# A change to a kernel

A Trainium2 kernel in raw Bass. Each change is traced through the code before it is run; then its result is given, and at the end why.

## The inputs

From the reference program:

~~~python
kernel_name = 'mk_recurrent_d1_jaxref_r8_9545c3'
~~~

The reference program's inputs, by name, type and shape:

~~~text
L0_attn_qkv: float32 [2, 1024, 256]
L0_attn_in_proj: float32 [768, 256]
L0_attn_in_proj_bias: float32 [768]
L0_attn_out_w: float32 [256, 256]
L0_attn_out_b: float32 [256]
L0_attn_alibi_slopes: float32 [16]
L0_ffn_w_norm: float32 [256]
L0_ffn_w_router: float32 [256, 32]
L0_ffn_w_gate: float32 [32, 256, 176]
L0_ffn_w_up: float32 [32, 256, 176]
L0_ffn_w_down: float32 [32, 176, 256]
L0_ffn_sw_gate: float32 [256, 704]
L0_ffn_sw_up: float32 [256, 704]
L0_ffn_sw_down: float32 [704, 256]
L0_ffn_w_shared_gate: float32 [256, 1]
~~~

## The kernel

This version passes the check below. Parts that the changes do not touch are left out, as marked.

~~~python
from contextlib import ExitStack
import concourse.bass as bass
from concourse import mybir
F32 = mybir.dt.float32
F32R = mybir.dt.float32r
BF16 = mybir.dt.bfloat16
I32 = mybir.dt.int32
U32 = mybir.dt.uint32
ALU = mybir.AluOpType
ACT = mybir.ActivationFunctionType
AX_X = mybir.AxisListType.X
P = 128
B, S, D = 2, 1024, 256
T = B * S
NT = T // P
NQ = S // P
KC = D // P
H = 16
DH = D // H
E, TOPK, F, CAP = 32, 4, 176, 128
FE = F // 2
# ... lines 22 to 30 left out
UNITS = B * H
SLOTS = 4
# ... lines 33 to 37 left out
O_BANK, AUX = 5, 6
TR, SA, GU, SB, DN = range(5)
# ... lines 40 to 44 left out
    return QK1 + j if b else QK0 + j + (j >= 4)
def step_tile(s):
    return NQ - 1 - s
AHEAD = 2 * NQ
P1_BANK = [0, 2, 0, 2, 0, 1, 0, 2]
P2_BANK = [4, 4, 4, 4, 3, 3, 3, 3]
P2_LATE = [4, 0, 4, 0, 3, 0, 3, 0]
# ... lines 52 to 57 stand in the diff
    order = []
    while any(queues.values()):
        c = min((c for c in queues if queues[c]), key=lambda c: (filled[c], -c))
        s, _ = queues[c].pop(0)
        filled[c] += 2 if c >= step_tile(s) else 1
        order.append((s, c))
    return order
def build(nc, x, in_proj, in_b, out_w, out_b, slopes, w_norm, w_router, w_gate, w_up, w_down,
          sw_gate, sw_up, sw_down, w_sg, out):
    ctx = ExitStack()
    with ctx:
        def sb(name, shape, dt=F32):
            return ctx.enter_context(nc.sbuf_tensor(name, shape, dt))
        def sem(name):
            return ctx.enter_context(nc.semaphore(name))
        def dram(name, shape, dt=F32):
            return nc.dram_tensor(name, shape, dt, kind="Internal").ap()
        xf_rows = dram("xf_rows", (T, D + E))
        moe_rows = dram("moe_rows", (T + CAP, D))
        q_parts = dram("q_parts", (3, B * D, S), BF16)
        k_parts = dram("k_parts", (3, B * D, S), BF16)
        q_alibi = dram("q_alibi", (UNITS, 15, S), BF16)
        k_alibi = dram("k_alibi", (UNITS, 15, S), BF16)
        att_rows = dram("att_rows", (B * D, S))
        XN = sb("XN", [P, NT, D])
# ... lines 83 to 85 left out
        XNT = sb("XNT", [P, KC, T])
        XFT = sb("XFT", [P, KC, T])
        SH = XNT[:, :, :].rearrange("p a (t d) -> p (a t) d", d=D)
        ATTS = stf.rearrange("p (a b s) -> p a b s", b=B, a=KC)
        VS = sb("VS", [P, UNITS, NQ * DH])
        PB = sb("PB", [P, 2, 36 * P])
        pbf = PB[:, :, :].rearrange("p a n -> p (a n)")
        OH = pbf[:, 0:1024].bitcast(BF16).rearrange("p (t k e) -> p t k e", t=NT, k=TOPK)
        PROD = pbf[:, 3072:4096].bitcast(BF16).rearrange("p (t k e) -> p t k e", t=NT, k=TOPK)
# ... lines 95 to 100 stand in the diff
        WU = [sb(f"WU{r}", [P, KC, F]) for r in range(SLOTS)]
        WDS = sb("WDS", [P, SLOTS, 2, D])
        WD = [WDS[0:FE, r] for r in range(SLOTS)]
        PLACE = WDS[:, :, :, :].rearrange("p r a d -> p (r a d)").bitcast(BF16)\
            .rearrange("p (h n c) -> p h n c", h=2, c=CAP)
        SWGH = sb("SWGH", [P, KC, FS], F32R)
        SWUH = sb("SWUH", [P, KC, FS], F32R)
# ... lines 108 to 126 left out
        vsb = VS[0:H, :, :].rearrange("p u n -> p (u n)").bitcast(BF16).rearrange("p (a s) -> p a s", s=S)
# ... lines 128 to 152 left out
        UL = sb("UL", [P, UNITS])
# ... lines 154 to 169 left out
        HE = sb("HE", [FE, 2, CAP])
# ... lines 171 to 174 left out
        BPART = HE[0:1, :, :].rearrange("p a n -> p (a n)").bitcast(BF16)
# ... lines 176 to 187 left out
        PSB = ctx.enter_context(nc.psum_tensor("PSB", [P, 8, 512], F32))
        psf = PSB[:, :, :].rearrange("p a n -> p (a n)")
# ... lines 190 to 233 left out
        exp1_done = sem("exp1_done")
        p2_ready = sem("p2_ready")
        exp2_done = sem("exp2_done")
        clamp_done = sem("clamp_done")
        pv_done = sem("pv_done")
        v_ready = sem("v_ready")
        o_evacuated = sem("o_evacuated")
# ... lines 241 to 249 left out
        shared_out = sem("shared_out")
        tanh_ready = sem("tanh_ready")
        silu_chain = sem("silu_chain")
        silu_done = sem("silu_done")
        block_ready = sem("block_ready")
        scale_ready = sem("scale_ready")
        idx_ready = sem("idx_ready")
        xe_loaded = [sem(f"xe_loaded{r}") for r in range(2)]
        xet_ready = sem("xet_ready")
        ye_ready = sem("ye_ready")
# ... lines 260 to 266 stand in the diff
        fin_product = sem("fin_product")
        fin_mm = sem("fin_mm")
        fin_z = sem("fin_z")
        fin_e = sem("fin_e")
        fin_out = sem("fin_out")
        stored = sem("stored")
        def bank(n):
            return PSB[:, n % 8, :]
        class Link:
            def __init__(self, eng, semaphore):
                self.eng, self.semaphore, self.n = eng, semaphore, 0
            def __call__(self, ins):
                self.n += 1
                ins.then_inc(self.semaphore, 1)
                self.eng.wait_ge(self.semaphore, self.n)
        def values_of(g):
            b, t = 2 * g // NQ, 2 * g % NQ
            return VS[:, b * H:(b + 1) * H, DH * t:DH * (t + 2)].rearrange("p h (a d) -> p a h d", a=2)
        def products_of(n):
            return bank(n).rearrange("p (a h d) -> p a h d", a=2, d=DH)
        def hold(eng, semaphore, count):
            eng.wait_ge(semaphore, count)
            eng.sem_inc(held, 1)
        def unit(it, k, per=1, add=0):
            return it * (SLOTS * per) + (per * k + add)
        def turn(it, k, n, per=1, add=0):
            return it * (SLOTS // n * per) + (per * (k // n) + add)
        def aux(it, k, a):
            n = AUX_TASKS * k + a
            return n % 2, it * (SLOTS * AUX_TASKS // 2) + n // 2
        def silu_index(k, task):
            return 10 * (k // SLOTS) + 3 * (k % SLOTS) + (0 if k % SLOTS == 3 else {SA: 0, GU: 1, SB: 2}[task])
        def silu(it, k, task):
            return it * 10 + silu_index(k, task)
        def aux_done(it, k, task):
            if task == TR:
                return xet_ready, unit(it, k, 1, 1)
            if task == DN:
                return ye_ready, unit(it, k, 1, 1)
# ... lines 306 to 318 stand in the diff
        def is_last(it, k):
            return isinstance(it, int) and unit(it, k) == UNITS - 1
        block = ctx.enter_context(nc.Block())
        @block.sync
        def _(sp):
            x_t = x.rearrange("b (t p) d -> p (b t) d", p=P)
            for g in range(4):
                sp.dma_start(XN[:, 4 * g:4 * g + 4, :], x_t[:, 4 * g:4 * g + 4, :]).then_inc(x_loaded[g], 16)
# ... lines 327 to 362 left out
            sp.dma_start(moe_rows[0:T].rearrange("(t p) d -> p t d", p=P), XN[:, :, :]).then_inc(moe_started, 16)
            sp.dma_start(moe_rows[T:T + CAP], XN[:, 0, :]).then_inc(moe_started, 16)
# ... lines 365 to 395 left out
            def load_expert(u, slot):
                sp.dma_start(WG[slot][:, :, :], w_gate[bass.ds(u, 1)].rearrange("o (a p) f -> p (o a) f", p=P))\
                    .then_inc(expert_loaded[slot], 16)
                sp.dma_start(WU[slot][:, :, :], w_up[bass.ds(u, 1)].rearrange("o (a p) f -> p (o a) f", p=P))\
                    .then_inc(expert_loaded[slot], 16)
                sp.dma_start(WD[slot][:, :, :], w_down[bass.ds(u, 1)].rearrange("o (a p) d -> p (o a) d", p=FE))\
                    .then_inc(expert_loaded[slot], 16)
# ... lines 403 to 411 left out
            load_keys(DH, 1, 1)
            for n in range(12, 16):
                store_parts(n)
            for u in (2, 3):
                load_stack(u * DH, u, u)
            sp.wait_ge(sw_split, 2 * SLOTS)
# ... lines 418 to 434 stand in the diff
                    store_shift(it, k + 1)
                if isinstance(it, int) and k == UNITS - 2:
                    sp.wait_ge(p2_ready, (UNITS - 2) * NQ)
# ... lines 438 to 443 stand in the diff
                        sp.wait_ge(o_stored[r], 64 * (UNITS // SLOTS + 1))
                    load_attended(1)
            def store_shift(it, k):
                hold(sp, c_turned, unit(it, k, 1, 1))
                rows = QS[k % SLOTS]
                for a in range(3):
                    sp.dma_start(rows[SHIFT + a:SHIFT + a + 1, :].rearrange("o (t q) -> o t q", q=P),
                                 CT[NQ * a:NQ * a + NQ, :]).then_inc(c_rows_ready, 16)
            def store_heads(it, k):
                hold(sp, o_evacuated, unit(it, k, 1, 1))
                rows = att_rows[bass.ds(unit(it, k, DH), DH), :].rearrange("d (t q) -> d t q", q=P)
                for c in range(4):
                    sp.dma_start(rows[:, c:NQ - c:NQ - 1 - 2 * c, :], OEV[32 * c:32 * c + DH, k % SLOTS, :, :])\
                        .then_inc(o_stored[k % SLOTS], 16)
            def load_attended(b):
                rows = att_rows[b * D:(b + 1) * D].rearrange("(a p) t -> p a t", p=P)
# ... lines 460 to 472 stand in the diff
            def begin(n):
                if n >= 8:
                    pe.wait_ge(pro_free[n % 8], n // 8)
                return bank(n)
            pe.wait_ge(w_loaded, 32)
            pe.wait_ge(mask_ready, 5)
# ... lines 479 to 494 left out
            transpose_rows(XN0, XN, xn_ready)
# ... lines 496 to 543 left out
            def add_bias(o, first):
                return pe.matmul(o.rearrange("p (a d) -> p a d", a=2), ONEB[0:BROWS, :],
                                 B3[:, first:first + D].unsqueeze(1).broadcast_to([BROWS, 2, D]),
                                 start=False, stop=True, skip_group_check=True)
            pe.wait_ge(bias_ready, 1)
            for g in range(8):
# ... lines 550 to 556 left out
                add_bias(o, 0).then_inc(pro_ready[(V0 + g) % 8], 1)
# ... lines 558 to 572 left out
            def pass1(it, k, s):
# ... lines 574 to 579 left out
                if k > 0 or used > 0:
                    pe.wait_ge(exp1_done, unit(it, k, NQ, used))
# ... lines 582 to 592 left out
            def pass2(it, k, s, ahead):
# ... lines 594 to 598 left out
                if s == 4 and ahead:
                    pe.wait_ge(exp1_done, unit(it, k, NQ, AHEAD + 4))
                if ahead or (s == 0 and not is_last(it, k)):
                    pe.wait_ge(exp2_done, unit(it, k, NQ, s))
                else:
                    pe.wait_ge(exp1_done, UNITS * NQ)
# ... lines 605 to 614 left out
            def values(it, k, batch):
                par = k % 2
                if batch == 0:
                    pe.wait_ge(o_evacuated, unit(it, k))
                    pe.wait_ge(v_ready, unit(it, k, 1, 1))
                    pe.wait_ge(c_turned, unit(it, k, 1, 2) if exists(it, k + 1) else UNITS)
                pe.wait_ge(clamp_done, unit(it, k, NQ, VALUE_BATCH[batch][-1] + 1))
                for s, c in value_order(batch):
                    j, far = step_tile(s), NQ - 1 - c
                    probs = PB[:, par, prob_offset(s):prob_offset(s) + (s + 1) * P].rearrange("p (t q) -> p t q", q=P)
                    o = PSB[32 * c:32 * c + 32, O_BANK, 0:2 * P].rearrange("p (t q) -> p t q", q=P)
# ... lines 626 to 633 left out
            def aux_begin(it, k, task):
                if task >= 2:
                    pe.wait_ge(*aux_done(it, k, task - 2))
                elif k >= 1:
                    pe.wait_ge(*aux_done(it, k - 1, task + AUX_TASKS - 2))
                b, _ = aux(it, k, task)
                return PSB[:, AUX + b, :], aux_ready[b]
            def c_transpose(it, k):
                pe.wait_ge(c_parts_ready, unit(it, k, 1, 1))
                if k >= 2:
                    pe.wait_ge(c_turned, unit(it, k))
                    pe.wait_ge(o_evacuated, unit(it, k, 1, -1))
                pe.transpose(PSB[0:3 * NQ, O_BANK, C_COL:C_COL + P // 2].bitcast(BF16),
                             C3[:, :, :].rearrange("p a t -> p (a t)"), IDB[:, :]).then_inc(c_flipped, 1)
            def expert_transpose(it, k, o, ready):
                pe.wait_ge(xe_loaded[k % 2], turn(it, k, 2, 16, 16))
                for c in range(KC):
                    ins = pe.transpose(o[:, c * P:(c + 1) * P], XE[:, k % 2, c * P:(c + 1) * P], IDF[:, :])
                ins.then_inc(ready, 1)
            def expert_up(it, k, part):
                slot = k % SLOTS
                b, _ = aux(it, k, GU)
                o, ready = PSB[:, AUX + b, :], aux_ready[b]
                if part == 0:
                    aux_begin(it, k, GU)
# ... lines 659 to 661 left out
                for f in range(2):
                    for c in range(KC):
                        ins = pe.matmul(o[0:FE, (2 * part + f) * P:(2 * part + f + 1) * P],
                                        w[:, c, f * FE:(f + 1) * FE], XET[:, c, :],
# ... lines 666 to 668 left out
            def expert_down(it, k, o, ready):
                slot = k % SLOTS
                pe.wait_ge(silu_done, silu(it, k, GU) + 1)
                for f in range(2):
                    ins = pe.matmul(o[:, 0:D], HE[:, f, :], WD[slot][:, f, :], start=(f == 0), stop=(f == 1))
                ins.then_inc(ready, 1)
            def shared(it, k, task, part):
                slot, which = k % SLOTS, 0 if task == SA else 1
                b, _ = aux(it, k, task)
                o, ready = PSB[:, AUX + b, :], aux_ready[b]
                if part == 0:
                    aux_begin(it, k, task)
# ... lines 681 to 693 left out
                                            stop=(c == KC - 1 and w is left))
                else:
                    if which == 0 and part == 0:
                        pe.wait_ge(silu_done, silu(it, k, GU))
                    for ch in range(3 * part, 3 * part + 3):
                        m = FSZ[ch]
                        ins = pe.matmul(o[:, 0:D], HS[0:m, ch, which * P:(which + 1) * P], SWD[0:m, ch, :],
# ... lines 701 to 728 stand in the diff
                    if exists(it, k):
# ... lines 730 to 751 stand in the diff
            def task(n):
                act.wait_ge(pro_ready[n % 8], n // 8 + 1)
                return bank(n)
            def evacuate(n, dst, src):
                act.activation(dst, src, ACT.Copy).then_inc(pro_free[n % 8], 1)
            act.wait_ge(stat_ready, 1)
            act.activation(NRM[:, 1, :], NRM[:, 0, :], ACT.Sqrt).then_inc(sqrt_ready, 1)
# ... lines 759 to 773 left out
            evacuate_rows(XF0, XFT)
# ... lines 775 to 811 left out
            def exp1(it, k, s):
                i, par = step_tile(s), k % 2
                base = P1_BANK[s] * 512
                sc = psf[:, base:base + (i + 1) * P]
                act.wait_ge(max_ready, unit(it, k, NQ, s + 1))
                if s == 0 and k >= 2:
                    act.wait_ge(c_parts_ready, unit(it, k, 1, -1))
                act.activation(sc, sc, ACT.Exp, bias=NEGM[:, par, i:i + 1],
                               accum_out=LSUM[:, par, i:i + 1]).then_inc(exp1_done, 1)
# ... lines 821 to 827 left out
            def exp_seed(it, k):
                act.wait_ge(seed_ready, unit(it, k, 1, 1))
                act.activation(LEX[:, :], LNS[:, :], ACT.Exp).then_inc(seed_exp, 1)
            def aux_task(it, k, a):
                b, before = aux(it, k, a)
                act.wait_ge(aux_ready[b], before + 1)
                return PSB[:, AUX + b, :]
            def tanh_gate(it, k, task_, rows):
                z = silu_index(k, task_)
                o = aux_task(it, k, task_)
                if z >= 2:
                    act.wait_ge(silu_done, silu(it, k, task_) - 1)
                act.activation(ET[0:rows, z % 2, :], o[0:rows, 0:BLK], ACT.Tanh, scale=0.5)\
                    .then_inc(tanh_ready, 1)
            def shared(it, k, task_):
                which = 0 if task_ == SA else 1
                slot = k % SLOTS
                if slot < 3:
                    tanh_gate(it, k, task_, FSZ[2 * slot + which])
                else:
                    o = aux_task(it, k, task_)
                    t = turn(it, k, SLOTS, 2, which)
# ... lines 850 to 860 stand in the diff
                if k >= 1:
                    act.wait_ge(ye_free, unit(it, k))
# ... lines 863 to 883 stand in the diff
                        exp1(it, k + 2, s)
            phases(act, phase)
            for g in range(NT // 2):
                if g < NT // 2 - 1:
                    act.wait_ge(moe_loaded[g], 16)
                else:
                    act.wait_ge(fin_z, 1)
                e = XFT[:, :, :].rearrange("p c n -> p (c n)")[:, 512 * g:512 * (g + 1)]
                act.activation(e, XN[:, 2 * g:2 * g + 2, :].rearrange("p a d -> p (a d)"), ACT.Tanh, scale=0.5).then_inc(fin_e, 1)
        @block.vector
        def _(dve):
            link = Link(dve, dve_self)
            def root(stats, n):
# ... lines 897 to 900 left out
                link(dve.tensor_scalar(stats[:, 3, :], stats[:, 4, :], -0.5, 1.5, ALU.mult, ALU.add))
                link(dve.tensor_tensor(stats[:, 5, :], stats[:, 3, :], stats[:, 2, :], ALU.mult))
            for t in range(NT):
                dve.wait_ge(x_loaded[t // 4], 16)
                ins = dve.bn_stats(BNS[:, t, :], XN[:, t, :])
# ... lines 906 to 915 left out
            dve.tensor_scalar(NRM[:, 0, :], MV[:, :, 1], LN_EPS, None, ALU.add).then_inc(stat_ready, 1)
# ... lines 917 to 919 left out
            dve.tensor_scalar(NR2[:, 0, :], NR2[:, 3, :], RMS_EPS, None, ALU.add).then_inc(stat_ready, 1)
# ... lines 921 to 934 left out
            for t in range(NT):
                dve.tensor_scalar(XN[:, t, :], XN[:, t, :], MV[:, t, 0:1], NRM[:, 5, t:t + 1],
# ... lines 937 to 946 left out
            for t in range(NT):
                dve.scalar_tensor_tensor(out=XF[:, t, :], in0=XN[:, t, :], scalar=NR2[:, 5, t:t + 1],
# ... lines 949 to 971 left out
            link(dve.tensor_tensor(PROD[:, :, 0:2, :], OH[:, :, 0:2, :], OH[:, :, 2:4, :], ALU.add))
            dve.tensor_tensor(MB[:, :, :], PROD[:, :, 0, :], PROD[:, :, 1, :], ALU.add).then_inc(onehot_ready, 1)
# ... lines 974 to 983 left out
            link(dve.tensor_reduce(PK[:, :, :], PROD, AX_X, ALU.add))
# ... lines 985 to 994 left out
            link(dve.tensor_reduce(ZS[:, :], LE[:, :, :], AX_X, ALU.add))
# ... lines 996 to 998 left out
            link(dve.tensor_scalar(SG[:, :], SGE[:, :], 0.5, 0.5, ALU.mult, ALU.add))
            def finish_table():
# ... lines 1001 to 1004 left out
                link(dve.scalar_tensor_tensor(out=TOK[:, :], in0=DUMP[:, :], scalar=float(P), in1=o[:, 0:E],
                                              op0=ALU.mult, op1=ALU.add))
                dve.tensor_scalar(table[:, :, 0], TOK[:, :], -1.0, 0.0, ALU.add, ALU.max).then_inc(pro_free[POS0 % 8], 1)
                link(dve.tensor_scalar(DUMP[:, :], TOK[:, :], 0.0, IOP[:, 1:2], ALU.is_equal, ALU.mult))
                link(dve.tensor_tensor(DUMP[:, :], DUMP[:, :], TOK[:, :], ALU.add))
                dve.tensor_scalar(table[:, :, 1], DUMP[:, :], -1.0, None, ALU.add).then_inc(table_ready, 1)
# ... lines 1011 to 1031 left out
            dve.tensor_reduce(TS[:, :, :], XNT[:, :, :].rearrange("p c (b t) -> p c b t", b=B), AX_X, ALU.add)\
# ... lines 1033 to 1038 left out
            def row_max(it, k, s):
                i, par = step_tile(s), k % 2
                base = P1_BANK[s] * 512
                dve.wait_ge(p1_ready, unit(it, k, NQ, s + 1))
                if s == 0 and k >= 2:
                    dve.wait_ge(c_parts_ready, unit(it, k, 1, -1))
                dve.tensor_reduce(NEGM[:, par, i:i + 1], psf[:, base:base + (i + 1) * P], AX_X, ALU.max,
                                  negate=True).then_inc(max_ready, 1)
# ... lines 1047 to 1050 left out
            def turn_shift(it, k):
                dve.wait_ge(c_flipped, unit(it, k, 1, 1))
                if k >= 1:
                    dve.wait_ge(c_rows_ready, unit(it, k, 48))
                dve.tensor_copy(CT[:, :], PSB[0:3 * NQ, O_BANK, C_COL:C_COL + P // 2].bitcast(BF16))\
                    .then_inc(c_turned, 1)
            def silu_up(it, k, task_, dst, rows):
                b, _ = aux(it, k, task_)
                z = silu_index(k, task_)
                n = silu(it, k, task_)
                psum = PSB[0:rows, AUX + b, :]
                if not (isinstance(n, int) and n == 0):
                    dve.wait_ge(silu_done, n)
                dve.wait_ge(tanh_ready, n + 1)
                dve.scalar_tensor_tensor(out=RT[0:rows, :], in0=ET[0:rows, z % 2, :], scalar=1.0,
                                         in1=psum[:, 0:BLK], op0=ALU.add, op1=ALU.mult).then_inc(silu_chain, 1)
                dve.wait_ge(silu_chain, n + 1)
                dve.scalar_tensor_tensor(out=dst, in0=RT[0:rows, :], scalar=0.5, in1=psum[:, BLK:2 * BLK],
                                         op0=ALU.mult, op1=ALU.mult).then_inc(silu_done, 1)
            def shared(it, k, task_):
                slot = k % SLOTS
                if slot == 3:
                    return
                ch = 2 * slot + (0 if task_ == SA else 1)
                if ch == 0 and k >= SLOTS:
                    b, before = aux(it, k - 1, SB)
                    dve.wait_ge(aux_ready[b], before + 1)
                silu_up(it, k, task_, HS[0:FSZ[ch], ch, :], FSZ[ch])
            def evacuate_heads(it, k):
                slot = k % SLOTS
                dve.wait_ge(pv_done, unit(it, k, 2, 2))
                dve.wait_ge(o_stored[slot], turn(it, k, SLOTS, 64, 64))
                u = unit(it, k)
# ... lines 1084 to 1136 stand in the diff
            link(pool.memset(IDF[:, :], 0.0))
            link(pool.memset(IDB[:, :], 0.0))
            link(pool.memset(MQ[:, :], 0.0))
            link(pool.memset(MK[:, :], 0.0))
            link(pool.memset(ONEB[:, :], 1.0))
            link(pool.memset(LT[:, :], 1.0))
            link(pool.memset(B3[:, :], 0.0))
# ... lines 1144 to 1172 left out
            pool.iota(IOP[:, 1:2], [[0, 1]], base=T + 1, channel_multiplier=1,
# ... lines 1174 to 1183 left out
            def chain(it, k):
# ... lines 1185 to 1188 left out
                hold(pool, exp1_done, unit(it, k, NQ, NQ))
                pool.tensor_scalar(LNS[:, :], lsum.bitcast(I32), LN_SLOPE, LN_BASE, ALU.mult, ALU.add)\
# ... lines 1191 to 1194 left out
                pool.tensor_tensor(cc, NEGM[:, par, :], LNS[:, :], ALU.add).then_inc(c_chain, 1)
# ... lines 1196 to 1198 left out
                pool.tensor_scalar(t, t, -1.0, None, ALU.add).then_inc(c_chain, 1)
                hold(pool, c_chain, unit(it, k, 11, 3))
                pool.tensor_scalar(a, t, -1 / 3, 0.5, ALU.mult, ALU.add).then_inc(c_chain, 1)
# ... lines 1202 to 1204 left out
                pool.tensor_scalar(a, a, -1.0, None, ALU.add).then_inc(c_chain, 1)
# ... lines 1206 to 1208 left out
                pool.tensor_tensor(cc, cc, a, ALU.add).then_inc(c_chain, 1)
# ... lines 1210 to 1216 left out
                pool.tensor_tensor(C3[:, 2, :], t, C3[:, 1, :], ALU.subtract).then_inc(c_parts_ready, 1)
            pool.wait_ge(sw_loaded, 16 * 10)
            for places, high, left in ((WG, SWGH, SWGL), (WU, SWUH, SWUL)):
                for r in range(SLOTS):
                    a, f0 = r // 2, r % 2 * (FS // 2)
                    w = places[r][:, :, :].rearrange("p a f -> p (a f)")
                    h = high[:, a, f0:f0 + FS // 2]
# ... lines 1224 to 1230 stand in the diff
                return tile[:, start:start + n] if isinstance(start, int) else tile[:, bass.ds(start, n)]
            def prepare_values(it, k):
                par = k % 2
                if k >= 2:
                    hold(pool, pv_done, unit(it, k, 2, -2))
                vflat = VS[:, :, :].rearrange("p u n -> p (u n)")
                pool.tensor_copy(VH[:, par, :, 0:DH],
                                 sbuf_cols(vflat, unit(it, k, NQ * DH), NQ * DH)
                                 .rearrange("p (t d) -> p t d", d=DH)).then_inc(v_ready, 1)
            def gather(it, k):
                slot, par = k % SLOTS, k % 2
                pool.tensor_copy(IDX[:, slot, :], sbuf_cols(TABS, unit(it, k, 2), 2)).then_inc(idx_ready, 1)
                hold(pool, idx_ready, unit(it, k, 1, 1))
                if k >= 2:
                    hold(pool, xet_ready, unit(it, k, 1, -1))
                pool.indirect_dma_start(
                    out=XE[:, par, :], out_offset=None, in_=xf_rows,
                    in_offset=bass.IndirectOffsetOnAxis(ap=IDX[:, slot, 0:1].bitcast(U32), axis=0),
                    bounds_check=T - 1, oob_is_err=False).then_inc(xe_loaded[par], 16)
            def copy_block(it, k):
                c0 = turn(it, k, SLOTS, BLK)
                src = XFT[:, :, c0:c0 + BLK] if isinstance(c0, int) else XFT[:, :, bass.ds(c0, BLK)]
                pool.tensor_copy(XFH[:, :, :], src).then_inc(block_ready, 1)
                hold(pool, block_ready, turn(it, k, SLOTS, 2, 1))
                pool.tensor_tensor(XFL[:, :, :], src, XFH[:, :, :].bitcast(F32), ALU.subtract).then_inc(block_ready, 1)
            def copy_scales(it, k):
                if k >= SLOTS:
                    hold(pool, *aux_done(it, k - 1, SB))
                pool.tensor_copy(SGB[:, :], sbuf_cols(SG, turn(it, k, SLOTS, 2), 2)).then_inc(scale_ready, 1)
            def add_shared(it, k):
                g = turn(it, k, SLOTS, 1, -1)
                hold(pool, moe_added, unit(it, k, 16))
                tiles = SH[:, 2 * g:2 * g + 2, :] if isinstance(it, int) else SH[:, bass.ds(turn(it, k, SLOTS, 2, -2), 2), :]
                rows = moe_rows[bass.ds(turn(it, k, SLOTS, BLK, -BLK), BLK), :].rearrange("(t p) d -> p t d", p=P)
                pool.dma_start(rows, tiles, accum_op=ALU.add).then_inc(shared_added, 16)
            def scatter(it, k):
                slot, par = k % SLOTS, k % 2
                hold(pool, ye_ready, unit(it, k, 1, 1))
                if k >= 1:
                    hold(pool, moe_added, unit(it, k, 16))
                if k % SLOTS == 0 and k >= SLOTS:
                    hold(pool, shared_added, turn(it, k, SLOTS, 16))
                pool.sem_inc(ye_free, 1)
                pool.indirect_dma_start(
# ... lines 1275 to 1281 stand in the diff
            pool.wait_ge(split_stored[3], 64)
# ... lines 1283 to 1311 stand in the diff
def kernel(**inputs):
    import numpy as _np
    import concourse.bacc as _bacc
    from concourse import mybir as _mybir
    from concourse.bass_utils import run_bass_kernel_spmd as _run
    nc = _bacc.Bacc("TRN2", target_bir_lowering=False, num_devices=1)
# ... lines 1318 to 1326 left out
~~~

## The check

Each version is built for the chip and then run in the instruction-level simulator with its race detector on. The run must end, and the outputs must be finite and agree with the reference within bounds. A version can fail by a data race, a semaphore race, a deadlock, NaN or inf, wrong values, a read of memory that it has not written, or a refusal by the build. The simulator fills memory that was never written with NaN and refuses most reads of bytes that still belong to an earlier tile.

## Change 1, to the kernel above

~~~diff
--- before.py
+++ after.py
@@ -52,6 +52,8 @@
 def prob_offset(s):
     return s * (s + 1) // 2 * P
 VALUE_BATCH = (range(0, 7), range(7, 8))
+LEAD = 2
+PROJECT_BANK = [6, 7, 1, 2, 0, 3, 4, 5]
 def value_order(batch):
     queues = {c: [(s, c) for s in VALUE_BATCH[batch] if step_tile(s) <= NQ - 1 - c] for c in range(4)}
     filled = {c: 0 for c in queues}
@@ -95,6 +97,8 @@
         IDS = pbf[:, 1024:3072].bitcast(BF16).rearrange("p (t k w e) -> p t k w e", t=NT, k=TOPK, w=2)
         INW = pbf[:, 0:1536].rearrange("p (a d) -> p a d", a=6)
         OW = pbf[:, 1536:2048].rearrange("p (a d) -> p a d", a=2)
+        xagain = VS[:, :, :].rearrange("p u n -> p (u n)")
+        X = xagain.rearrange("p (t d) -> p t d", d=D)
         QS = [STACKS[:, r, :] for r in range(SLOTS)]
         KS = [STACKS[:, SLOTS + r, :] for r in range(SLOTS)]
         WG = [sb(f"WG{r}", [P, KC, F]) for r in range(SLOTS)]
@@ -260,7 +264,7 @@
         moe_added = sem("moe_added")
         ye_free = sem("ye_free")
         att_loaded = [sem(f"att_loaded{b}") for b in range(B)]
-        out_seeded = sem("out_seeded")
+        x_again = sem("x_again")
         shared_added = sem("shared_added")
         moe_loaded = [sem(f"moe_loaded{g}") for g in range(NT // 2)]
         fin_gate = sem("fin_gate")
@@ -306,13 +310,13 @@
             if task != GU and k % SLOTS == 3:
                 return shared_out, turn(it, k, SLOTS, 2, 1 if task == SA else 2)
             return silu_done, silu(it, k, task) + 1
-        def phases(eng, phase, peel=2):
-            for k in range(peel):
+        def phases(eng, phase, first=2, turns=UNITS // SLOTS - 1):
+            for k in range(-LEAD, first):
                 phase(0, k)
-            with eng.Fori(0, UNITS // SLOTS - 1) as it:
-                for k in range(peel, peel + SLOTS):
+            with eng.Fori(0, turns) as it:
+                for k in range(first, first + SLOTS):
                     phase(it, k)
-            for k in range(peel + UNITS - SLOTS, UNITS + 1):
+            for k in range(first + SLOTS * turns, UNITS + 1):
                 phase(0, k)
         def exists(it, k):
             return not isinstance(it, int) or 0 <= k < UNITS
@@ -418,17 +422,17 @@
             sp.wait_ge(place_free, 4)
             for u in range(4):
                 load_expert(u, u)
-            sp.dma_start(out.rearrange("b t d -> (b t) d"), x.rearrange("b t d -> (b t) d")).then_inc(out_seeded, 16)
             for r in range(RING):
                 sp.wait_ge(split_stored[r], 16 * len(range(r, 16, RING)))
             def phase(it, k):
                 if k >= 1 and exists(it, k + 3):
                     hold(sp, p2_ready, unit(it, k, NQ))
                     load_stack(unit(it, k, DH, 3 * DH), unit(it, k, 1, 3), (k + 3) % SLOTS)
-                if exists(it, k - 1) and exists(it, k + 3):
-                    bank_, before = aux(it, k - 1, DN)
+                w = k + LEAD
+                if exists(it, w - 1) and exists(it, w + 3):
+                    bank_, before = aux(it, w - 1, DN)
                     hold(sp, aux_ready[bank_], before + 1)
-                    load_expert(unit(it, k, 1, 3), (k + 3) % SLOTS)
+                    load_expert(unit(it, w, 1, 3), (w + 3) % SLOTS)
                 if exists(it, k - 1):
                     store_heads(it, k - 1)
                 if exists(it, k + 1):
@@ -438,6 +442,14 @@
                     for r in range(SLOTS):
                         sp.wait_ge(o_stored[r], 64 * (H // SLOTS + 1))
                     load_attended(0)
+                    sp.wait_ge(v_ready, UNITS)
+                    sp.dma_start(X, x_t).then_inc(x_again, 16)
+                if isinstance(it, int) and k == UNITS - 1:
+                    sp.wait_ge(moe_added, 16 * UNITS)
+                    sp.wait_ge(shared_added, 16 * (UNITS // SLOTS - 1))
+                    moe_t = moe_rows[0:T].rearrange("(t p) d -> p t d", p=P)
+                    for g in range(NT // 2):
+                        sp.dma_start(XN[:, 2 * g:2 * g + 2, :], moe_t[:, 2 * g:2 * g + 2, :]).then_inc(moe_loaded[g], 16)
                 if isinstance(it, int) and k == UNITS:
                     sp.wait_ge(p2_ready, UNITS * NQ)
                     for r in range(SLOTS):
@@ -460,13 +472,11 @@
                 sp.dma_start(ATTS[:, :, b, :], rows).then_inc(att_loaded[b], 16)
             for r in range(SLOTS):
                 sp.sem_inc(o_stored[r], 64)
-            store_shift(0, 0)
-            phases(sp, phase, 1)
-            sp.wait_ge(moe_added, 16 * UNITS)
-            sp.wait_ge(shared_added, 16 * (UNITS // SLOTS - 1))
-            moe_t = moe_rows[0:T].rearrange("(t p) d -> p t d", p=P)
+            phases(sp, phase, 1, UNITS // SLOTS - 2)
+            out_t = out.rearrange("b (t p) d -> p (b t) d", p=P)
             for g in range(NT // 2):
-                sp.dma_start(XN[:, 2 * g:2 * g + 2, :], moe_t[:, 2 * g:2 * g + 2, :]).then_inc(moe_loaded[g], 16)
+                sp.wait_ge(fin_out, g + 1)
+                sp.dma_start(out_t[:, 2 * g:2 * g + 2, :], X[:, 2 * g:2 * g + 2, :]).then_inc(stored, 16)
             sp.wait_ge(stored, 16 * (NT // 2))
         @block.tensor
         def _(pe):
@@ -701,28 +711,26 @@
                                         start=(ch == 0), stop=(ch == NF - 1))
                 if part:
                     ins.then_inc(ready, 1)
-            for u in range(2):
-                for s in range(NQ):
-                    pass1(0, u, s)
-            c_transpose(0, 0)
             def project(g):
                 if g == 0:
+                    pe.wait_ge(ye_ready, UNITS)
+                    pe.wait_ge(shared_out, 2 * (UNITS // SLOTS))
+                    pe.wait_ge(exp1_done, UNITS * NQ)
+                if g == NT // 4:
                     pe.wait_ge(exp2_done, UNITS * NQ)
+                    pe.wait_ge(o_evacuated, UNITS)
                 if 2 * g % NQ == 0:
                     pe.wait_ge(att_loaded[2 * g // NQ], 16)
-                if g == O_BANK:
-                    pe.wait_ge(o_evacuated, UNITS)
-                if g == AUX:
-                    pe.wait_ge(ye_ready, UNITS)
-                    pe.wait_ge(shared_out, 2 * (UNITS // SLOTS))
+                o = PSB[:, PROJECT_BANK[g], :]
                 for a in range(2):
                     t = 2 * g + a
                     b, tb = t // NQ, t % NQ
                     for c in range(KC):
-                        pe.matmul(PSB[:, g, a * D:(a + 1) * D], ATTS[:, c, b, tb * P:(tb + 1) * P],
+                        pe.matmul(o[:, a * D:(a + 1) * D], ATTS[:, c, b, tb * P:(tb + 1) * P],
                                   OWT[:, c, :], start=(c == 0 and a == 0), stop=False, skip_group_check=True)
-                add_bias(PSB[:, g, :], D).then_inc(fin_mm, 1)
+                add_bias(o, D).then_inc(fin_mm, 1)
             def phase(it, k):
+                w = k + LEAD
                 for s in range(NQ):
                     if exists(it, k + 2):
                         pass1(it, k + 2, s)
@@ -730,22 +738,24 @@
                         pass2(it, k, s, exists(it, k + 2))
                     if s == 0 and exists(it, k - 1):
                         values(it, k - 1, 0)
-                    if s == 1 and exists(it, k - 1):
-                        expert_down(it, k - 1, *aux_begin(it, k - 1, DN))
-                    if s == 1 and exists(it, k):
-                        expert_transpose(it, k, *aux_begin(it, k, TR))
+                    if s == 1 and exists(it, w - 1):
+                        expert_down(it, w - 1, *aux_begin(it, w - 1, DN))
+                    if s == 1 and exists(it, w):
+                        expert_transpose(it, w, *aux_begin(it, w, TR))
                     if s == 2 and exists(it, k - 1):
                         values(it, k - 1, 1)
-                    if s in (2, 3) and exists(it, k):
-                        shared(it, k, SA, s - 2)
-                    if s in (4, 5) and exists(it, k):
-                        expert_up(it, k, s - 4)
+                    if s in (2, 3) and exists(it, w):
+                        shared(it, w, SA, s - 2)
+                    if s in (4, 5) and exists(it, w):
+                        expert_up(it, w, s - 4)
                     if s == 5 and exists(it, k + 1):
                         c_transpose(it, k + 1)
-                    if s in (6, 7) and exists(it, k):
-                        shared(it, k, SB, s - 6)
+                    if s in (6, 7) and exists(it, w):
+                        shared(it, w, SB, s - 6)
+                    if s in (3, 5, 6, 7) and is_last(it, k):
+                        project((3, 5, 6, 7).index(s))
             phases(pe, phase)
-            for g in range(NT // 2):
+            for g in range(NT // 4, NT // 2):
                 project(g)
         @block.scalar
         def _(act):
@@ -850,11 +860,6 @@
                     act.wait_ge(scale_ready, turn(it, k, SLOTS, 1, 1))
                     dst = SH[:, t, :] if isinstance(t, int) else SH[:, bass.ds(t, 1), :].rearrange("p o d -> p (o d)")
                     act.activation(dst, o[:, 0:D], ACT.Copy, scale=SGB[:, which:which + 1]).then_inc(shared_out, 1)
-            for u in range(2):
-                for s in range(NQ):
-                    exp1(0, u, s)
-                    if u == 1 and s == 1:
-                        exp_seed(0, 0)
             def weigh(it, k):
                 o = aux_task(it, k, DN)
                 act.wait_ge(idx_ready, unit(it, k, 1, 1))
@@ -863,21 +868,22 @@
                 act.activation(YE[:, k % 2, :], o[:, 0:D], ACT.Copy,
                                scale=XE[:, k % 2, bass.ds(unit(it, k, 1, D), 1)]).then_inc(ye_ready, 1)
             def phase(it, k):
+                w = k + LEAD
                 for s in range(NQ):
-                    if s == 0 and exists(it, k - 1):
-                        shared(it, k - 1, SB)
-                    if s == 2 and exists(it, k):
-                        o = aux_task(it, k, TR)
+                    if s == 0 and exists(it, w - 1):
+                        shared(it, w - 1, SB)
+                    if s == 2 and exists(it, w):
+                        o = aux_task(it, w, TR)
                         act.activation(XET[:, :, :].rearrange("p c m -> p (c m)"), o[:, 0:D], ACT.Copy)\
                             .then_inc(xet_ready, 1)
-                    if s == 4 and exists(it, k):
-                        shared(it, k, SA)
-                    if s == 6 and exists(it, k):
-                        tanh_gate(it, k, GU, FE)
+                    if s == 4 and exists(it, w):
+                        shared(it, w, SA)
+                    if s == 6 and exists(it, w):
+                        tanh_gate(it, w, GU, FE)
                     if exists(it, k):
                         exp2(it, k, s, exists(it, k + 2))
-                    if s == 1 and exists(it, k - 1):
-                        weigh(it, k - 1)
+                    if s == 1 and exists(it, w - 1):
+                        weigh(it, w - 1)
                     if s == 1 and exists(it, k + 1):
                         exp_seed(it, k + 1)
                     if exists(it, k + 2):
@@ -1084,53 +1090,66 @@
                 ul = UL[:, u:u + 1] if isinstance(u, int) else UL[:, bass.ds(u, 1)]
                 dve.tensor_scalar(OEV[:, slot, :, :], PSB[:, O_BANK, 0:2 * P].rearrange("p (t q) -> p t q", q=P),
                                   ul, None, ALU.add).then_inc(o_evacuated, 1)
-            for u in range(2):
-                for s in range(NQ):
-                    row_max(0, u, s)
-            turn_shift(0, 0)
             dve.wait_ge(pro_free[U0 % 8], U0 // 8 + 1)
             def phase(it, k):
+                w = k + LEAD
                 for s in range(NQ):
                     if s > 0 and exists(it, k):
                         clamp(it, k, s - 1)
                     if exists(it, k + 2):
                         row_max(it, k + 2, s)
-                    if s == 0 and exists(it, k - 1):
-                        shared(it, k - 1, SB)
+                    if s == 0 and exists(it, w - 1):
+                        shared(it, w - 1, SB)
                     if s == 0 and exists(it, k - 1):
                         clamp(it, k - 1, NQ - 1)
                     if s == 3 and exists(it, k - 1):
                         evacuate_heads(it, k - 1)
-                    if s == 4 and exists(it, k):
-                        shared(it, k, SA)
+                    if s == 4 and exists(it, w):
+                        shared(it, w, SA)
                     if s == 5 and exists(it, k + 1):
                         turn_shift(it, k + 1)
-                    if s == 6 and exists(it, k):
-                        if exists(it, k - 1):
-                            b, before = aux(it, k - 1, DN)
+                    if s == 6 and exists(it, w):
+                        if exists(it, w - 1):
+                            b, before = aux(it, w - 1, DN)
                             dve.wait_ge(aux_ready[b], before + 1)
-                        silu_up(it, k, GU, HE[:, :, :].rearrange("p f c -> p (f c)"), FE)
-            def gated_output(g):
+                        silu_up(it, w, GU, HE[:, :, :].rearrange("p f c -> p (f c)"), FE)
+            def gate(g):
                 c = slice(512 * g, 512 * (g + 1))
                 dve.wait_ge(moe_loaded[g], 16)
                 dve.wait_ge(fin_e, g + 1)
                 dve.scalar_tensor_tensor(out=zf[:, c], in0=ef[:, c], scalar=1.0, in1=zf[:, c],
                                          op0=ALU.add, op1=ALU.mult).then_inc(fin_gate, 1)
+            def product(g):
+                c = slice(512 * g, 512 * (g + 1))
                 dve.wait_ge(fin_mm, g + 1)
                 dve.wait_ge(fin_gate, g + 1)
-                dve.scalar_tensor_tensor(out=ef[:, c], in0=PSB[:, g, :], scalar=0.5, in1=zf[:, c],
+                dve.scalar_tensor_tensor(out=ef[:, c], in0=PSB[:, PROJECT_BANK[g], :], scalar=0.5, in1=zf[:, c],
                                          op0=ALU.mult, op1=ALU.mult).then_inc(fin_product, 1)
+            def add_input(g):
+                c = slice(512 * g, 512 * (g + 1))
+                dve.wait_ge(x_again, 16)
+                dve.wait_ge(fin_product, g + 1)
+                dve.tensor_tensor(xagain[:, c], xagain[:, c], ef[:, c], ALU.add).then_inc(fin_out, 1)
             phases(dve, phase)
             dve.wait_ge(ye_ready, UNITS)
             zf = XN[:, :, :].rearrange("p t d -> p (t d)")
             shf = SH.rearrange("p t d -> p (t d)")
             ef = XFT[:, :, :].rearrange("p c n -> p (c n)")
-            for g in range(NT // 2):
-                if g == NT // 2 - 2:
-                    c = slice(512 * (g + 1), 512 * (g + 2))
-                    dve.wait_ge(moe_loaded[g + 1], 16)
-                    dve.tensor_tensor(zf[:, c], zf[:, c], shf[:, c], ALU.add).then_inc(fin_z, 1)
-                gated_output(g)
+            c = slice(512 * (NT // 2 - 1), 512 * (NT // 2))
+            dve.wait_ge(moe_loaded[NT // 2 - 1], 16)
+            dve.tensor_tensor(zf[:, c], zf[:, c], shf[:, c], ALU.add).then_inc(fin_z, 1)
+            for g in range(NT // 4):
+                gate(g)
+                product(g)
+                if g >= 1:
+                    add_input(g - 1)
+            for g in range(NT // 4, NT // 2):
+                gate(g)
+                if g == NT // 4:
+                    add_input(g - 1)
+            for g in range(NT // 4, NT // 2):
+                product(g)
+                add_input(g)
         @block.gpsimd
         def _(pool):
             link = Link(pool, pool_self)
@@ -1224,7 +1243,6 @@
                     link(pool.tensor_copy(h, w))
                     pool.tensor_tensor(left[:, a, f0:f0 + FS // 2], w, h.bitcast(F32), ALU.subtract)\
                         .then_inc(sw_split, 1)
-            chain(0, 0)
             for n in range(V0, V0 + 8):
                 pool.wait_ge(pro_free[n % 8], n // 8 + 1)
             def sbuf_cols(tile, start, n):
@@ -1275,7 +1293,6 @@
                     out=moe_rows, out_offset=bass.IndirectOffsetOnAxis(ap=IDX[:, slot, 1:2].bitcast(U32), axis=0),
                     in_=YE[:, par, :], in_offset=None, bounds_check=T + CAP - 1, oob_is_err=True,
                     compute_op=ALU.add).then_inc(moe_added, 16)
-            prepare_values(0, 0)
             pool.wait_ge(table_ready, 1)
             pool.wait_ge(xf_stored, 32)
             pool.wait_ge(moe_started, 32)
@@ -1283,29 +1300,24 @@
             gather(0, 0)
             copy_block(0, 0)
             def phase(it, k):
+                w = k + LEAD
                 if exists(it, k + 1):
                     chain(it, k + 1)
-                if exists(it, k - 1):
-                    scatter(it, k - 1)
+                if exists(it, w - 1):
+                    scatter(it, w - 1)
                 if exists(it, k + 1):
                     prepare_values(it, k + 1)
-                if exists(it, k + 1):
-                    gather(it, k + 1)
-                if exists(it, k) and k % SLOTS == 0:
-                    copy_scales(it, k)
-                    if k >= SLOTS:
-                        add_shared(it, k)
-                if exists(it, k) and k % SLOTS == SLOTS - 1 and exists(it, k + 1):
-                    b, before = aux(it, k - 1, SB)
+                if exists(it, w + 1):
+                    gather(it, w + 1)
+                if exists(it, w) and w % SLOTS == 0:
+                    copy_scales(it, w)
+                    if w >= SLOTS:
+                        add_shared(it, w)
+                if exists(it, w) and w % SLOTS == SLOTS - 1 and exists(it, w + 1):
+                    b, before = aux(it, w - 1, SB)
                     hold(pool, aux_ready[b], before + 1)
-                    copy_block(it, k + 1)
-            phases(pool, phase)
-            pool.wait_ge(out_seeded, 16)
-            ef = XFT[:, :, :].rearrange("p c n -> p (c n)").rearrange("p (t d) -> p t d", d=D)
-            out_t = out.rearrange("b (t p) d -> p (b t) d", p=P)
-            for g in range(NT // 2):
-                pool.wait_ge(fin_product, g + 1)
-                pool.dma_start(out_t[:, 2 * g:2 * g + 2, :], ef[:, 2 * g:2 * g + 2, :], accum_op=ALU.add).then_inc(stored, 16)
+                    copy_block(it, w + 1)
+            phases(pool, phase, 1)
 _INS = ['L0_attn_qkv', 'L0_attn_in_proj', 'L0_attn_in_proj_bias', 'L0_attn_out_w', 'L0_attn_out_b',
         'L0_attn_alibi_slopes', 'L0_ffn_w_norm', 'L0_ffn_w_router', 'L0_ffn_w_gate', 'L0_ffn_w_up',
         'L0_ffn_w_down', 'L0_ffn_sw_gate', 'L0_ffn_sw_up', 'L0_ffn_sw_down', 'L0_ffn_w_shared_gate']
~~~

### Trace

1. Hunks in order.
 - Constants: `LEAD = 2` and `PROJECT_BANK = [6, 7, 1, 2, 0, 3, 4, 5]`.
 - `X`/`xagain` alias VS. `out_seeded` becomes `x_again`.
 - `phases` starts at k = -2, with `first` and `turns`.
 - SP: expert loads follow w = k + 2, x is reloaded into VS, moe rows are loaded at k = 31, and SP writes `out`.
 - PE: the explicit warm-up is removed, expert tasks move to w, and `project` uses new banks with four calls inside unit 31.
 - ACT: warm-up removed, expert tasks at w.
 - DVE: the same, and the tail splits into `gate`, `product` and `add_input`.
 - Pool: `chain(0, 0)` and `prepare_values(0, 0)` move into the phases, expert work goes to w, and the accumulating output DMA is gone.

2. Loop ranges. `exists` is always true for a register `it`, so does any loop run past unit 31?
 - PE, ACT and DVE: first 2, turns 7, so the last trip is it=6, k=5, unit 29. There k+2 = 31 and w = 31, and no w+1 is used.
 - Pool: `phases(pool, phase, 1)` ends its loop at unit 28. `gather(it, w + 1)` reaches 31, and the tail runs k = 29..32.
 - SP: turns 6, so the loop ends at unit 24. `w + 3` is 29, and the tail runs k = 25..32 with bounds checked.
 No loop runs over.

3. Warm-up order. PE phase -2 does pass1(0, s), with `expert_transpose(0)` at s=1 waiting for `xe_loaded[0]` at 16.
 - Pool issues `gather(0, 0)` and `copy_block(0, 0)` before its phases, and nothing printed there needs PE's phase.
 - ACT turns TR(0) at s=2. SA(0) ends at s=3 and is gated at s=4. GU begins at PE s=4 after `xet_ready`. SB at s=6 waits for SA's `silu_done`, which DVE gives at s=4.
 - At phase -1, Pool's `chain(0, 0)` waits for eight `exp1_done`, all from ACT's phase -2. `exp_seed(0)` on ACT at s=1 follows `weigh(0)`, whose product is PE's `expert_down(0)` at s=1.
 No cycle appears.

4. Are banks 6 and 7 free for the earlier expert tasks? PE waits on `xe_loaded[0]`, and Pool passed `pool.wait_ge(pro_free[n % 8], n // 8 + 1)` for eight consecutive n before that gather. All eight banks are covered for the V tasks. The U0 task lies in unprinted lines, so its bank is not judged.

5. Pool cycles in a middle trip, k=10. `chain(11)` needs exp1 of unit 11, done in phase 9. `scatter(11)` needs `weigh(11)` on ACT in phase 10, s=1, and that needs `ye_free` at 11, given by scatter(10) in Pool's phase 9. `prepare_values(11)` needs `pv_done` 20, which is values(9), in PE's phase 10 at s=0 and 2. `gather(13)` needs `xet_ready` 12. These advance.

6. Expert indices. `silu`, `turn` and `aux` are called with w in 4..7 and the same `it`. `silu_index` adds 10 per four units, so parities and slots follow the unit number. `add_shared` runs at w = 4, 8, ..., 28, which is seven times, matching SP's 16 * 7.

7. VS reuse. The reload waits for `v_ready` at 32. Each increment is on Pool's `tensor_copy` out of VS, the only printed reader left in the unit phases. `add_input` waits for `x_again` at 16 and for `fin_product`. SP's store waits for `fin_out`. Those bytes are closed.

8. XN reload at k = 31 waits for `moe_added` 512 and `shared_added` 112. Pool's scatter(31) is in its phase 30, so SP does not block what feeds it.

9. Projection during unit 31. `(3, 5, 6, 7).index(s)` gives project(0) at s=3 in bank 6, project(1) at s=5 in bank 7, project(2) at s=6 in bank 1, and project(3) at s=7 in bank 2. The waits under `g == 0` are `ye_ready` 32, `shared_out` 16 and `exp1_done` 256. These free 6, 7 and the pass1 use of 1 and 2. Does pass2 of unit 31 use bank 1?

10. For k = 31, `exists(it, k + 2)` is false, so `ahead` is false, and `is_last` sends pass2 to `pe.wait_ge(exp1_done, UNITS * NQ)`. That wait makes sense only for the `P2_LATE` banks, `[4, 0, 4, 0, 3, 0, 3, 0]`. The selecting line is left out. The width follows from `prob_offset(s):prob_offset(s) + (s + 1) * P`.
 - s=5: 768 fp32 columns from bank 0, so bank 0 and half of bank 1.
 - s=6: 896 columns from bank 3, so banks 3 and 4.
 - s=7: 1024 columns from bank 0, so all of banks 0 and 1.
 Bank 1 is therefore live across s=5 to s=7.

11. PE order around it: pass2(31, 5) into banks 0 and 1, project(1), pass2(31, 6) into 3 and 4, project(2) into bank 1, pass2(31, 7) into 0 and 1. ACT's `exp2(31, 5)` reads banks 0 and 1. What orders that read before project(2)'s write? `project(2)` has no exp2 wait: `pe.wait_ge(exp2_done, UNITS * NQ)` stands only under `g == NT // 4`, which is 4. pass2(31, 6) needs its own banks 3 and 4, last read by exp2(31, 4), so reuse gives no reason to wait for exp2(31, 5); its exact wait is unprinted. The Trainium skill's PSUM page says a TensorE write with a ScalarE read in one bank × quadrant is a collision that hardware does not arbitrate.

12. A second consequence follows. pass2(31, 7) writes bank 1 after project(2) raised `fin_mm` to 3, with no printed wait for DVE's `product(2)`. DVE reaches `product` only after its phases, whose last clamp follows exp2(31, 7). So it would read scores instead of the projection for tiles 4 and 5. Wrong values follow even if the timing is kind.

13. project(3) in bank 2 is clear of `P2_LATE`. Projects 4 to 7 (banks 0, 3, 4, 5) wait for all exp2 and `o_evacuated`. DVE operands: `product` has one PSUM input, and the X and ef operands are full 128-partition SBUF tiles. These are legal.

14. Weighing. Start-up, indices and the reuse of VS and XN hold. Bank 1 is claimed by project(2) while late pass2 still owns it. The unordered PE write against the ACT read of exp2(31, 5) is met first. The overwrite by pass2(31, 7) would give wrong values behind it. The remaining doubt is the unprinted choice of bank and wait inside pass2. The forecast is a data race in PSUM bank 1.

Verdict before the run: it fails with a data race (chance of passing: 12 in 100).

### Result

The version failed with a data race.

~~~text
PsumBankConflict: PSUM bank conflict (core 0): PE WRITE(PSB) and the earlier Activation READ(PSB) both use PSUM bank 1, partitions 0-31, and nothing orders them: the earlier instruction is Activation instruction #781 and engine PE is only synchronized with Activation instructions through #780.
Prior Instruction I-3233 : ACT Activation wait:S[p2_ready]>=254 out=[dt.float32@PB_set+6528:[[9216, 128], [1, 768]]] in=[dt.float32@PSB_set:[[4096, 128], [1, 768]], 0, 1, 0] func=ActivationFunctionType.Exp  update:S[exp2_done]++1
Current Instruction I-2403 :  PE Matmult out=[dt.float32@PSB_set+512:[[4096, 128], [1, 256]]] in=[dt.float32@OWT_set:[[512, 128], [1, 256]], dt.float32@STACKS_set+512:[[4096, 128], [1, 128]]] start_tensor_calc=True stop_tensor_calc=False tile_size=(128, 128) tile_position=(0, 0) 
~~~

## Trying a fix

Steps 9 to 12 found it: `project(2)` is PE I-2403 (`STACKS_set+512`, tile 4), and `exp2(31, 5)` is Activation I-3233 (`p2_ready` 254, #781). Only banks 6, 7 and 2 suit unit 31, so `project(3)` takes bank 1 after `exp2_done` reaches 256.

~~~diff
--- before.py
+++ after.py
@@ -54,5 +54,5 @@
 VALUE_BATCH = (range(0, 7), range(7, 8))
 LEAD = 2
-PROJECT_BANK = [6, 7, 1, 2, 0, 3, 4, 5]
+PROJECT_BANK = [6, 7, 2, 1, 0, 3, 4, 5]
 def value_order(batch):
     queues = {c: [(s, c) for s in VALUE_BATCH[batch] if step_tile(s) <= NQ - 1 - c] for c in range(4)}
@@ -717,5 +717,5 @@
                     pe.wait_ge(shared_out, 2 * (UNITS // SLOTS))
                     pe.wait_ge(exp1_done, UNITS * NQ)
-                if g == NT // 4:
+                if g == 3:
                     pe.wait_ge(exp2_done, UNITS * NQ)
                     pe.wait_ge(o_evacuated, UNITS)
@@ -753,8 +753,8 @@
                     if s in (6, 7) and exists(it, w):
                         shared(it, w, SB, s - 6)
-                    if s in (3, 5, 6, 7) and is_last(it, k):
-                        project((3, 5, 6, 7).index(s))
+                    if s in (3, 5, 6) and is_last(it, k):
+                        project((3, 5, 6).index(s))
             phases(pe, phase)
-            for g in range(NT // 4, NT // 2):
+            for g in range(3, NT // 2):
                 project(g)
         @block.scalar
~~~

Projects 0 to 2 keep clear of the late scores, and `project(3)` enters bank 1 only after every exp2 read. All eight `fin_mm` increments keep their order. The moved `o_evacuated` wait is met by DVE before its tail, so no cycle appears. The remaining risk is a second fault that the bank conflict hid, in the new tail, the reuse of VS or the unprinted pass2 lines. Chance of passing: 84 in 100.

The patched version passed the check.

The run confirms that the new order closes the bank conflict and that no later fault shows in this check; the patched version was not run on a chip. It cures the fault and gives up `project(3)` inside unit 31. The `o_evacuated` wait also moves to g=3, though the evacuation reads only bank 5, `project(7)`'s; g == 7 would do. That bank 1 stays in use at s=7 rests on left-out `pass2` lines, and no run tested the hunks singly.

## Why change 1 failed

The deciding rule is the one on the Trainium skill's PSUM page: two engines must not use one bank and quadrant at once. Before the change, `pe.wait_ge(exp2_done, UNITS * NQ)` stood at g=0, with every projection after the phases. By that page a chip that overlaps the two accesses raises `PSUM_COLLISION` and the reader mostly gets wrong data (not run).

The trace in hindsight. The forecast before the first run was right. Steps 10 and 11 decided it: 768 columns from bank 0 reach bank 1, and `project(2)` has no `exp2_done` wait. Both left open the unprinted bank choice and wait in `pass2`; the message settles them for `exp2(31, 5)`.

Step 6 is false in "called with w in 4..7" for SP and Pool: their loops start at first=1, so w is 3..6. Its seven `add_shared` calls still hold.

Step 12's second fault, pass2(31, 7) overwriting bank 1 before `product(2)`, was not shown by a run. It rests on the unprinted bank choice at s=7. The patched version is safe from it either way: bank 1 goes to `project(3)`, after the phases.

To carry over. When projections or other tail work move inside a unit that still uses PSUM, list each remaining access with its full column width, since 768 fp32 columns from the start of a bank reach into the next. Find the wait that orders each earlier access by another engine before the new write, and the one that holds each later write to those bytes until the new result has been read.
